# A change to a kernel

A Trainium2 kernel in raw Bass. Each change is traced through the code before it is run; then its result is given, and at the end why.

## The inputs

From the reference program:

~~~python
kernel_name = 'mk_cond_seq_d2_seqx_r4_045e4b'
~~~

The reference program's inputs, by name, type and shape:

~~~text
x: float32 [32, 256, 256]
cond_256: float32 [32, 64]
L0_cond_norm_w: float32 [256, 64]
L0_cond_up_w: float32 [2048, 256]
L0_cond_down_w: float32 [256, 1024]
L1_cond_Wd: float32 [128, 256]
L1_cond_bd: float32 [128]
L1_cond_Wu: float32 [256, 128]
L1_cond_bu: float32 [256]
L1_cond_Wdd: float32 [32768, 64]
L1_cond_bdd: float32 [32768]
L1_cond_Wdu: float32 [32768, 64]
L1_cond_bdu: float32 [32768]
~~~

## The kernel

This version passes the check below. Parts that the changes do not touch are left out, as marked.

~~~python
from contextlib import ExitStack
import concourse.bass as bass
from concourse import mybir
F32 = mybir.dt.float32
F16 = mybir.dt.float16
BF16 = mybir.dt.bfloat16
I32 = mybir.dt.int32
ALU = mybir.AluOpType
ACT = mybir.ActivationFunctionType
AX = mybir.AxisListType
P = 128
B, S, D = 32, 256, 256
C = 64
FF = 1024
BN = 128
TPB = S // P
NT = B * TPB
KD = D // P
JF = FF // P
NC = FF // 512
DELTA_SCALE = 0.1
RMS_EPS = 1e-6
QUANT_EPS = 1e-5
QMAX = 127.0
ROUND = 1.5 * 2.0 ** 23
RSQRT_GUESS = float(0x5F3759DF)
GCH = 16
BCH = 8
CHUNK = GCH * P
NGC = P // GCH
NBK = P // BCH
NGEN = 2 * NGC
GENERATED = 2 * NGEN
POOL_COLS = 1152
POOL_PIECES = 4
U_SCALE = 256.0
W_SCALE = 256.0
C_SCALE = 16.0
A_SCALE = 256.0
XT_SLOTS = 2
XN_SLOTS = 4
QT_SLOTS = 3
AM_SLOTS = 8
X1_SLOTS = 24
X1N_SLOTS = 4
X1T_SLOTS = 3
AD_SLOTS = 3
OUT_SLOTS = 3
N_BASE = 4
N_SMALL = 2
N_NEWTON = 11
IDLE_FIRST = 6
IDLE_SECOND = 4
LAST_T = NT - 1
LAST_B = B - 1
LAST_ORDER = (1, 0)
HALF = FF // 2
PIECE = HALF // 2
DOWN = 3
FIRST = 4
CHUNK_STEP = [FIRST + q for q in range(NGEN)]
def adapter_step(b):
    return max(2 * b + 7, CHUNK_STEP[-1] + 4 + (4 * b + 2) // 3)
ADAPT = [adapter_step(b) for b in range(B)]
def adapter_splits(s):
    return [b for b in range(B) if (min(ADAPT[b] - 2, NT - 4 + b - (B - 4)) if b < LAST_B else NT - 2) == s]
def scales(s):
    return [b for b in range(3, B) if 2 * b - 2 == s]
def downs(s, c):
    late = {(4, 1): [0], (5, 0): [1], (5, 1): [2]}
    return late.get((s, c), [s - DOWN] if c == 0 and s - DOWN >= 3 else [])
def residuals(s):
    return {4: [0], 5: [1]}.get(s, [s - DOWN] if s - DOWN >= 3 else [])
def chunk(s, lag):
    return [q for q in range(NGEN) if CHUNK_STEP[q] + lag == s]
def sequences(s, lead):
    return [b for b in range(B) if ADAPT[b] - lead == s]
def outputs(s):
    return sequences(s, -1)
def split_tiles(s):
    return [t for t in range(NT) if max(ADAPT[t // TPB] - 4 + t % TPB, t + DOWN) == s]
def after(engine, semaphore, count):
    if count > 0:
        engine.wait_ge(semaphore, count)
def build(nc, xT, xn, condT, norm_wT, up_wT, down_wT, WdT, bd, WuT, bu, WddT, bddT, WduT, bduT, out):
    with ExitStack() as ctx:
        def sb(name, shape, dt):
            return ctx.enter_context(nc.sbuf_tensor(name, shape, dt))
        def sem(name):
            return ctx.enter_context(nc.semaphore(name))
        ones = sb("ones", [P, P], F32)
        zero = sb("zero", [P, 1], F32)
        threehalf = sb("threehalf", [P, TPB], F32)
        warm = sb("warm", [P, 1], F32)
        cond2 = sb("cond2", [P, B], F32)
        cdiag_hi = sb("cdiag_hi", [P, 2, B], F16)
        cdiag_lo = sb("cdiag_lo", [P, 2, B], F16)
        scaleT = sb("scaleT", [P, KD, B], F32)
        stage = sb("stage", [P, 2, CHUNK], F32)
        wsplit = sb("wsplit", [P, 2, 2, CHUNK], F16)
        up_hi = sb("up_hi", [P, NC, KD, 2, 512], F16)
        up_lo = sb("up_lo", [P, NC, KD, 2, 512], F16)
# ... lines 103 to 105 left out
        adapt = sb("adapt", [P, 2, B, 256], F32)
        raw_up = adapt[:, 1].rearrange("p b m -> p (b m)")[:, 0:NC * 2048].rearrange(
            "p (c k n) -> p c k n", c=NC, k=KD)
        bd_col = sb("bd_col", [P, 1], F32)
        bu_row = sb("bu_row", [P, D], F32)
        xT_s = sb("xT_s", [P, XT_SLOTS, KD, S], F32)
        xn_s = sb("xn_s", [P, XN_SLOTS, TPB, D], F32)
        xs_hi = sb("xs_hi", [P, 2, KD, S], F16)
        xs_lo = sb("xs_lo", [P, 2, KD, S], F16)
# ... lines 115 to 117 left out
        rms = sb("rms", [P, XN_SLOTS, TPB], F32)
        amax = sb("amax", [P, AM_SLOTS, 4], F32)
        gel = sb("gel", [P, NC, 512], F32)
        hid = sb("hid", [P, 2, FF], F32)
        qn = sb("qn", [P, 2, FF], BF16)
# ... lines 123 to 141 left out
        bank = [ctx.enter_context(nc.psum_tensor(f"bank{i}", [P, 512], F32)) for i in range(8)]
# ... lines 143 to 158 left out
        ld_cond = sem("ld_cond")
        ld_cond_again = sem("ld_cond_again")
# ... lines 161 to 165 left out
        ld_xT = [sem(f"ld_xT{i}") for i in range(XT_SLOTS)]
        ld_xn = [sem(f"ld_xn{i}") for i in range(XN_SLOTS)]
        const_ready = sem("const_ready")
        cdiag_ready = sem("cdiag_ready")
        scale_full = sem("scale_full")
        scale_ready = sem("scale_ready")
        up_hi_ready = sem("up_hi_ready")
        up_ready = sem("up_ready")
# ... lines 174 to 184 left out
        first_xs_hi = sem("first_xs_hi")
        xs_hi_done = sem("xs_hi_done")
        xs_done = sem("xs_done")
        sq_done = sem("sq_done")
        ms_done = sem("ms_done")
        guess_done = sem("guess_done")
        first_root = sem("first_root")
        newton = sem("newton")
        rms_done = sem("rms_done")
        u_full = sem("u_full")
        gelu_done = sem("gelu_done")
        hid_done = sem("hid_done")
# ... lines 197 to 201 left out
        qn_done = sem("qn_done")
# ... lines 203 to 233 left out
        stored = [sem(f"stored{i}") for i in range(OUT_SLOTS)]
        def u_banks(t, c):
            return (second_val[c], second_gate[c]) if t == 1 else (u_val[c], u_gate[c])
        def up_part(part, c, k):
            return part[:, c, k].rearrange("p v f -> p (v f)")
        def slot_count(n, slots):
            return 16 * (n // slots + 1)
        def ad_views(b, w):
            src = adapt[:, w, b, :].rearrange("p (x h m) -> p h x m", h=2, x=NBK)
            hi, lo = (part[:, w].rearrange("p (h x m) -> p h x m", h=2, x=NBK) for part in ad_parts(b))
            return src, hi, lo
        def ad_parts(b):
            if b >= B - 2:
                return late_ad_hi[:, b - B + 2], late_ad_lo[:, b - B + 2]
            return ad_hi[:, b % AD_SLOTS], ad_lo[:, b % AD_SLOTS]
        def mids(b):
            return (late_mid, late_mid_hi, late_mid_lo) if b in (B - 3, LAST_B) else (mid[:], mid_hi[:], mid_lo[:])
        block = ctx.enter_context(nc.Block())
        @block.sync
        def _(sp):
            def load_x(b):
                after(sp, xs_done, b - XT_SLOTS + 1)
                sp.dma_start(xT_s[:, b % XT_SLOTS], xT[b]).then_inc(ld_xT[b % XT_SLOTS], 16)
                after(sp, x1_done, (b - XN_SLOTS + 1) * TPB)
                sp.dma_start(xn_s[:, b % XN_SLOTS], xn[b]).then_inc(ld_xn[b % XN_SLOTS], 16)
            def load_chunk(q):
                after(sp, w_lo_v, q - 1)
                after(sp, w_lo_p, q - 1)
                src, at = (WddT, q) if q < NGC else (WduT, q - NGC)
                sp.dma_start(stage[:, q % 2, :], src[:, at * CHUNK:(at + 1) * CHUNK]).then_inc(ld_stage[q % 2], 16)
            def transpose_q(t):
                sp.wait_ge(qn_done, t + 1)
                after(sp, y_full, t - QT_SLOTS + 1)
                sp.sem_inc(turn)
                sp.dma_start(qT[:, t % QT_SLOTS], qn[:, t % 2], transpose=True).then_inc(qT_done[t % QT_SLOTS], 16)
            def transpose_x1(t):
                if t < LAST_T - 4:
                    sp.wait_ge(x1_lo_done, t + 1)
                else:
                    sp.wait_ge(late_lo_done, t - LAST_T + 5)
                after(sp, mid_full, t // TPB - X1T_SLOTS + 1)
                sp.sem_inc(turn)
                sp.dma_start(x1T[:, t // TPB % X1T_SLOTS, :, t % TPB], x1n[:, t % X1N_SLOTS].rearrange("p h d -> p (h d)"),
                             transpose=True).then_inc(x1T_done[t % X1N_SLOTS], 16)
            def store(b):
                sp.wait_ge(out_done, b + 1)
                sp.dma_start(out[b], out_s[:, b % OUT_SLOTS]).then_inc(stored[b % OUT_SLOTS], 16)
            def store_last():
                for n, i in enumerate(LAST_ORDER):
                    sp.wait_ge(out_done, LAST_B + 1 + n)
                    sp.dma_start(out[LAST_B, :, i], late_out[:, i]).then_inc(stored_last, 16)
            for n in range(NC * KD):
                sp.dma_start(raw_up[:, n // KD, n % KD], up_wT[:, n // KD, n % KD]).then_inc(ld_up[n], 16)
                if n == 0:
                    sp.dma_start(xT_s[:, 0], xT[0]).then_inc(ld_xT[0], 16)
            sp.dma_start(xn_s[:, 0], xn[0]).then_inc(ld_xn[0], 16)
            load_x(1)
            for i in range(2):
                part = slice(i * JF * D // 2, (i + 1) * JF * D // 2)
                sp.dma_start(raw_down[:, part], down_wT[:, part]).then_inc(ld_down[i], 16)
            load_x(2)
            for i, (w, b) in enumerate(((WdT, bddT), (WuT, bduT))):
# ... lines 296 to 323 left out
        def _(pool):
# ... lines 325 to 329 left out
            def low_part(q):
                pool.wait_ge(w_hi_p, q + 1)
                piece = POOL_COLS // POOL_PIECES
                for i in range(POOL_PIECES):
                    cols = slice(CHUNK - POOL_COLS + i * piece, CHUNK - POOL_COLS + (i + 1) * piece)
                    ins = nc.gpsimd.tensor_tensor(wsplit[:, q % 2, 1, cols], stage[:, q % 2, cols],
                                                  wsplit[:, q % 2, 0, cols], ALU.subtract)
                ins.then_inc(w_lo_p, 1)
            def rsqrt(b):
                nh, y, tmp = nwt[:, 1], nwt[:, 2], nwt[:, 3]
                pool.wait_ge(guess_done, b * 2 + 2)
                for n in range(3):
                    at = (b - 1) * N_NEWTON + 4 * n
                    if n:
                        pool.wait_ge(newton, at)
                    nc.gpsimd.tensor_tensor(tmp, y, y, ALU.mult).then_inc(newton, 1)
                    pool.wait_ge(newton, at + 1)
                    nc.gpsimd.tensor_tensor(tmp, tmp, nh, ALU.mult).then_inc(newton, 1)
                    pool.wait_ge(newton, at + 2)
                    nc.gpsimd.tensor_tensor(tmp, tmp, threehalf[:], ALU.add).then_inc(newton, 1)
                    pool.wait_ge(newton, at + 3)
                    if n < 2:
                        nc.gpsimd.tensor_tensor(y, y, tmp, ALU.mult).then_inc(newton, 1)
                    else:
                        after(pool, hid_done, (b - XN_SLOTS + 1) * TPB * NC)
                        nc.gpsimd.tensor_tensor(rms[:, b % XN_SLOTS], y, tmp, ALU.mult).then_inc(rms_done, 1)
            def dequantization(t):
                if t == 0:
                    pool.wait_ge(tern_ready, 1)
                pool.wait_ge(amax127_done, t + 1)
                a = amax[:, t % AM_SLOTS]
                nc.gpsimd.tensor_tensor(a[:, 3:4], a[:, 1:2], wsum[:, 1:2], ALU.mult).then_inc(deq_done, 1)
            def adapter_low(b):
                pool.wait_ge(ad_hi_done, b * 2 + 2)
                for w in range(2):
                    src, hi, lo = ad_views(b, w)
                    ins = nc.gpsimd.tensor_tensor(lo, src, hi, ALU.subtract)
                ins.then_inc(ad_done, 1)
            def identity():
                pool.wait_ge(const_ready, 5)
                for out_i in (ident, ident_b[:]):
                    nc.gpsimd.affine_select(out_i, ones[:], [[-1, P]], ALU.is_equal, 0.0, base=0, channel_multiplier=1
                                            ).then_inc(ident_ready, 1)
            def residual_low(t):
                pool.wait_ge(x1_hi_done, t + 1)
                parts = x1n[:, t % X1N_SLOTS]
                nc.gpsimd.tensor_tensor(parts[:, 1], x1[:, t % X1_SLOTS], parts[:, 0], ALU.subtract
                                        ).then_inc(late_lo_done, 1)
            def output_bias_last(i):
                pool.wait_ge(x1_done, LAST_T + i)
                nc.gpsimd.tensor_tensor(late_out[:, i], x1[:, (LAST_T - 1 + i) % X1_SLOTS], bu_row[:], ALU.add
                                        ).then_inc(outb_done, 1)
            def output_bias(b):
                if b == 0:
                    pool.wait_ge(ld_small, 16 * N_SMALL)
                pool.wait_ge(x1_done, b * TPB + TPB)
                after(pool, stored[b % OUT_SLOTS], 16 * (b // OUT_SLOTS))
                for i in range(TPB):
                    nc.gpsimd.tensor_tensor(out_s[:, b % OUT_SLOTS, i], x1[:, (b * TPB + i) % X1_SLOTS], bu_row[:], ALU.add
                                            ).then_inc(outb_done, 1)
            def base_sum():
                pool.wait_ge(ld_base, 16 * N_BASE)
                nc.gpsimd.tensor_scalar(bias_raw, bias_raw, DELTA_SCALE, None, ALU.mult).then_inc(base_ready, 1)
                pool.wait_ge(base_ready, 1)
                nc.gpsimd.tensor_tensor(base[:], base[:], bias_raw, ALU.add).then_inc(base_ready, 1)
                pool.wait_ge(base_ready, 2)
                nc.gpsimd.tensor_scalar(base[:], base[:], A_SCALE, None, ALU.mult).then_inc(base_ready, 1)
            def middle_low(b):
                pool.wait_ge(relu_done, b * 2 + 2)
                whole, hi, lo = mids(b)
                nc.gpsimd.tensor_tensor(lo, whole, hi, ALU.subtract).then_inc(mid_done, 1)
            rsqrt(1)
            base_sum()
            rsqrt(2)
            for t in range(FIRST - 2):
# ... lines 405 to 434 left out
        def _(act):
            def high_part(q):
                act.wait_ge(ld_stage[q % 2], slot_count(q, 2))
                after(act, gen_full, 2 * q - 2)
                first, rest = slice(CHUNK - POOL_COLS, CHUNK), slice(0, CHUNK - POOL_COLS)
                nc.scalar.activation(stage[:, q % 2, first], stage[:, q % 2, first], ACT.Copy, scale=W_SCALE
                                     ).then_inc(w_scaled, 1)
                nc.scalar.activation(wsplit[:, q % 2, 0, rest], stage[:, q % 2, rest], ACT.Copy, scale=W_SCALE
                                     ).then_inc(w_hi_v, 1)
                act.wait_ge(w_scaled, q + 1)
                nc.scalar.copy(wsplit[:, q % 2, 0, first], stage[:, q % 2, first]).then_inc(w_hi_p, 1)
            def scaled_high(b):
                act.wait_ge(scale_ready, 1)
                act.wait_ge(ld_xT[b % XT_SLOTS], slot_count(b, XT_SLOTS))
                after(act, u_full, (b - 1) * TPB * NC)
                for k in range(KD):
                    nc.scalar.activation(xs_hi[:, b % 2, k], xT_s[:, b % XT_SLOTS, k], ACT.Copy,
                                         scale=scaleT[:, k, b:b + 1]).then_inc(xs_hi_done, 1)
            def squares(b):
                after(act, sq_done, b * TPB)
                act.wait_ge(ld_xn[b % XN_SLOTS], slot_count(b, XN_SLOTS))
                after(act, ms_done, b - XN_SLOTS + 1)
                for i in range(TPB):
                    nc.scalar.activation(sq_junk[:, i], xn_s[:, b % XN_SLOTS, i], ACT.Square,
                                         accum_out=ssum[:, b % XN_SLOTS, i:i + 1]).then_inc(sq_done, 1)
            def gelu(t, c):
                if c == 0 and t % TPB == 0:
                    act.wait_ge(rms_done, t // TPB + 1)
                after(act, hid_done, (t - 1) * NC + c + 1)
                act.wait_ge(u_full, (c * TPB + t if t < TPB else t * NC + c) + 1)
                nc.scalar.activation(gel[:, c], u_banks(t, c)[1][:], ACT.Gelu,
                                     scale=rms[:, t // TPB % XN_SLOTS, t % TPB:t % TPB + 1]).then_inc(gelu_done, 1)
            def gelu_piece(i):
                after(act, hid_done, LAST_T * NC)
                act.wait_ge(u_full, LAST_T * NC + 2 + i)
                nc.scalar.activation(gel[:, 1, i * PIECE:(i + 1) * PIECE], piece_gate[i][:, 0:PIECE], ACT.Gelu,
                                     scale=rms[:, LAST_B % XN_SLOTS, LAST_T % TPB:LAST_T % TPB + 1]).then_inc(gelu_done, 1)
            def quantize(t):
                act.wait_ge(qscale_done, t + 1)
                part = hid[:, t % 2, 0:HALF] if t == LAST_T else hid[:, t % 2]
                nc.scalar.activation(part, part, ACT.Copy, bias=ROUND,
                                     scale=amax[:, t % AM_SLOTS, 2:3]).then_inc(q_done, 1)
            def quantized(t):
                act.wait_ge(q_done, t + 1)
                if t >= 2:
                    act.wait_ge(qT_done[(t - 2) % QT_SLOTS], slot_count(t - 2, QT_SLOTS))
                cols = slice(0, HALF if t == LAST_T else FF)
                nc.scalar.activation(qn[:, t % 2, cols], hid[:, t % 2, cols], ACT.Copy, bias=-ROUND).then_inc(qn_done, 1)
            def residual_high(t):
                act.wait_ge(x1_done, t + 1)
                if t >= X1N_SLOTS:
                    act.wait_ge(x1T_done[t % X1N_SLOTS], slot_count(t - X1N_SLOTS, X1N_SLOTS))
                nc.scalar.copy(x1n[:, t % X1N_SLOTS, 0], x1[:, t % X1_SLOTS]).then_inc(x1_hi_done, 1)
            def qT_evacuate():
                act.wait_ge(y_full, LAST_T - QT_SLOTS + 1)
                for i in range(2):
                    act.wait_ge(q_turned, 2 * i + 1)
                    nc.scalar.copy(qT[:, LAST_T % QT_SLOTS, 2 * i:2 * i + 2].rearrange("p f q -> p (f q)"),
                                   qT_ps[i][:, 0:2 * P]).then_inc(qT_a_done, 1)
            def x61_evacuate():
                act.wait_ge(mid_full, B - 2 - X1T_SLOTS + 1)
                act.wait_ge(x_turned, 1)
                nc.scalar.copy(x1T[:, (B - 2) % X1T_SLOTS, :, 1], x61_ps[:].rearrange("p (c q) -> p c q", q=P)
                               ).then_inc(x61T_done, 1)
            def x63_hi_evacuate():
                act.wait_ge(mid_full, LAST_B - X1T_SLOTS + 1)
                act.wait_ge(x_turned, 2)
                nc.scalar.copy(x1T[:, LAST_B % X1T_SLOTS, 0:KD, 1],
                               x63_hi_ps[:, 0:KD * P].rearrange("p (c q) -> p c q", q=P)).then_inc(x63T_hi_done, 1)
            def relu_last():
                act.wait_ge(mid_done, B - 2)
                act.wait_ge(o_full, B - 2)
                for n, i in enumerate(LAST_ORDER):
                    cols = slice(i * P, (i + 1) * P)
                    act.wait_ge(mid_full, LAST_B + 1 + n)
                    nc.scalar.activation(late_mid[:, cols], last_mid_ps[i][:, 0:P], ACT.Relu, bias=bd_col[:, 0:1],
                                         scale=1.0 / A_SCALE).then_inc(relu_done, 1)
            def relu(b):
                if b == 0:
                    act.wait_ge(ld_small, 16 * N_SMALL)
                act.wait_ge(mid_full, b + 1)
                if b < B - 3:
                    after(act, mid_done, b)
                    after(act, o_full, b)
                if b == B - 2:
                    act.wait_ge(mid_done, b - 1)
                    act.wait_ge(o_full, b - 1)
                for dst in mids(b)[0:2]:
                    nc.scalar.activation(dst, mid_ps[:, 0:S], ACT.Relu, bias=bd_col[:, 0:1],
                                         scale=1.0 / A_SCALE).then_inc(relu_done, 1)
            act.dma_start(cond2[0:C, :], condT).then_inc(ld_cond, 16)
            act.dma_start(normw, norm_wT).then_inc(ld_cond, 16)
            act.dma_start(cond2[C:2 * C, :], condT).then_inc(ld_cond_again, 16)
            act.wait_ge(const_ready, 2)
            nc.scalar.activation(warm[:], zero[:], ACT.Gelu)
            def absolute_sum(i):
                part = slice(i * JF * D // 2, (i + 1) * JF * D // 2)
                act.wait_ge(ld_down[i], 16)
                nc.scalar.activation(tern[:].rearrange("p j d -> p (j d)")[:, part], raw_down[:, part], ACT.Abs,
                                     accum_out=wsum[:, 3 * i:3 * i + 1]).then_inc(absum_ready, 1)
            for n in range(NC * KD):
                act.wait_ge(ld_up[n], 16)
                nc.scalar.activation(up_part(up_hi, n // KD, n % KD), raw_up[:, n // KD, n % KD], ACT.Copy, scale=U_SCALE
                                     ).then_inc(up_hi_ready, 1)
            squares(0)
            scaled_high(1)
            squares(1)
            gelu(0, 0)
            absolute_sum(0)
            gelu(0, 1)
            gelu(1, 0)
            gelu(1, 1)
            squares(2)
            gelu(2, 0)
            quantize(0)
            quantized(0)
            gelu(2, 1)
            absolute_sum(1)
            scaled_high(2)
            gelu(3, 0)
            quantize(1)
            quantized(1)
            gelu(3, 1)
            quantize(2)
            quantized(2)
            squares(3)
            for s in range(FIRST, NT):
                for b in sequences(s, -1):
                    relu(b)
                gelu(s, 0)
                quantize(s - 1)
                if s < LAST_T:
                    for t in split_tiles(s):
                        residual_high(t)
                if s == LAST_T:
                    gelu_piece(0)
                quantized(s - 1)
                if s < LAST_T:
                    gelu(s, 1)
                for q in chunk(s, 0):
                    high_part(q)
# ... lines 576 to 593 left out
        def _(dve):
            dve.wait_ge(scale_full, 1)
            nc.vector.tensor_scalar(scaleT[:], mid_ps[:, 0:KD * B].rearrange("p (k b) -> p k b", k=KD),
                                    1.0, None, ALU.add).then_inc(scale_ready, 1)
            def first_scaled_high():
                dve.wait_ge(scale_ready, 1)
                dve.wait_ge(ld_xT[0], 16)
                for k in range(KD):
                    nc.vector.tensor_scalar(xs_hi[:, 0, k], xT_s[:, 0, k], scaleT[:, k, 0:1], None, ALU.mult
                                            ).then_inc(first_xs_hi, 1)
            def split_cond():
                dve.wait_ge(ld_cond, 16 * 2)
                dve.wait_ge(ld_cond_again, 16)
                dve.wait_ge(const_ready, 4)
                for half in range(2):
                    rows = slice(half * C, (half + 1) * C)
                    nc.vector.tensor_scalar(cdiag_hi[rows, half], cond2[rows], C_SCALE, None, ALU.mult
                                            ).then_inc(cdiag_ready, 1)
                for half in range(2):
                    rows = slice(half * C, (half + 1) * C)
                    dve.wait_ge(cdiag_ready, half + 1)
                    nc.vector.scalar_tensor_tensor(out=cdiag_lo[rows, half], in0=cond2[rows], scalar=C_SCALE,
                                                   in1=cdiag_hi[rows, half], op0=ALU.mult, op1=ALU.subtract
                                                   ).then_inc(cdiag_ready, 1)
            def low_part(q):
                cols = slice(0, CHUNK - POOL_COLS)
                dve.wait_ge(w_hi_v, q + 1)
                nc.vector.scalar_tensor_tensor(out=wsplit[:, q % 2, 1, cols], in0=stage[:, q % 2, cols], scalar=W_SCALE,
                                               in1=wsplit[:, q % 2, 0, cols], op0=ALU.mult, op1=ALU.subtract
                                               ).then_inc(w_lo_v, 1)
            def evacuate(q, n):
# ... lines 625 to 629 left out
                nc.vector.scalar_tensor_tensor(
# ... lines 631 to 634 left out
                    op0=ALU.mult, op1=ALU.add).then_inc(gen_done, 1)
            def ternary_first():
                dve.wait_ge(absum_full, 1)
                nc.vector.tensor_scalar(wsum[:, 1:2], sum_ps, 1.0 / (D * FF), QUANT_EPS, ALU.mult, ALU.max
                                        ).then_inc(tern_ready, 1)
                dve.wait_ge(tern_ready, 1)
                nc.vector.reciprocal(wsum[:, 2:3], wsum[:, 1:2]).then_inc(tern_ready, 1)
                dve.wait_ge(tern_ready, 2)
                nc.vector.tensor_scalar(raw_down, raw_down, wsum[:, 2:3], ROUND, ALU.mult, ALU.add
                                        ).then_inc(tern_ready, 1)
            def ternary_second():
                dve.wait_ge(tern_ready, 3)
                nc.vector.tensor_scalar(raw_down, raw_down, ROUND + 1.0, ROUND - 1.0, ALU.min, ALU.max
                                        ).then_inc(tern_ready, 1)
            def ternary_third():
                dve.wait_ge(tern_ready, 4)
                nc.vector.tensor_scalar(tern[:].rearrange("p j d -> p (j d)"), raw_down, ROUND, None,
                                        ALU.subtract).then_inc(tern_ready, 1)
            def scaled_low(b):
                if b == 0:
                    dve.wait_ge(first_xs_hi, KD)
                else:
                    dve.wait_ge(xs_hi_done, b * KD)
                for k in range(KD):
                    ins = nc.vector.scalar_tensor_tensor(
                        out=xs_lo[:, b % 2, k], in0=xT_s[:, b % XT_SLOTS, k], scalar=scaleT[:, k, b:b + 1],
                        in1=xs_hi[:, b % 2, k], op0=ALU.mult, op1=ALU.subtract)
                ins.then_inc(xs_done, 1)
            def rsqrt_guess(b):
                dve.wait_ge(sq_done, b * TPB + TPB)
                after(dve, rms_done, b)
                nc.vector.tensor_scalar(nwt[:, 0], ssum[:, b % XN_SLOTS], U_SCALE ** 2 / D, RMS_EPS * U_SCALE ** 2,
                                        ALU.mult, ALU.add).then_inc(ms_done, 1)
                dve.wait_ge(ms_done, b + 1)
                nc.vector.tensor_scalar(nwt[:, 2].bitcast(I32), nwt[:, 0].bitcast(I32), -0.5, RSQRT_GUESS,
                                        ALU.mult, ALU.add).then_inc(guess_done, 1)
                nc.vector.tensor_scalar(nwt[:, 1], nwt[:, 0], -0.5, None, ALU.mult).then_inc(guess_done, 1)
            def gate(t, c):
                dve.wait_ge(gelu_done, t * NC + c + 1)
                if c == 0:
                    after(dve, qn_done, t - 1)
                nc.vector.scalar_tensor_tensor(
                    out=hid[:, t % 2, c * 512:(c + 1) * 512], in0=u_banks(t, c)[0][:],
                    scalar=rms[:, t // TPB % XN_SLOTS, t % TPB:t % TPB + 1], in1=gel[:, c],
                    op0=ALU.mult, op1=ALU.mult).then_inc(hid_done, 1)
            def quant_scale(t):
                a = amax[:, t % AM_SLOTS]
                dve.wait_ge(hid_done, t * NC + NC)
                nc.vector.tensor_reduce(a[:, 0:1], hid[:, t % 2], AX.X, ALU.max, apply_absolute_value=True
                                        ).then_inc(amax_done, 1)
                dve.wait_ge(amax_done, t + 1)
                nc.vector.tensor_scalar(a[:, 1:2], a[:, 0:1], QUANT_EPS, 1.0 / QMAX, ALU.max, ALU.mult
                                        ).then_inc(amax127_done, 1)
                dve.wait_ge(amax127_done, t + 1)
                nc.vector.reciprocal(a[:, 2:3], a[:, 1:2]).then_inc(qscale_done, 1)
            def gate_piece(i):
                dve.wait_ge(gelu_done, LAST_T * NC + 2 + i)
                cols = slice(HALF + i * PIECE, HALF + (i + 1) * PIECE)
                nc.vector.scalar_tensor_tensor(
                    out=hid[:, LAST_T % 2, cols], in0=piece_val[i][:, 0:PIECE],
                    scalar=rms[:, LAST_B % XN_SLOTS, LAST_T % TPB:LAST_T % TPB + 1], in1=gel[:, 1, i * PIECE:(i + 1) * PIECE],
                    op0=ALU.mult, op1=ALU.mult).then_inc(hid_done, 1)
            def maximum_second():
                cols = slice(HALF, HALF + PIECE)
                a = amax[:, LAST_T % AM_SLOTS]
                dve.wait_ge(hid_done, LAST_T * NC + 2)
                dve.wait_ge(amax_done, LAST_T + 2)
                nc.vector.tensor_reduce(a[:, 1:2], hid[:, LAST_T % 2, cols], AX.X, ALU.max, apply_absolute_value=True
                                        ).then_inc(amax_done, 1)
                dve.wait_ge(amax_done, LAST_T + 3)
                nc.vector.tensor_tensor(a[:, 0:1], a[:, 0:1], a[:, 1:2], ALU.max).then_inc(amax_done, 1)
            def maximum_first():
                dve.wait_ge(hid_done, LAST_T * NC + 1)
                a = amax[:, LAST_T % AM_SLOTS]
                nc.vector.tensor_reduce(a[:, 0:1], hid[:, LAST_T % 2, 0:HALF], AX.X, ALU.max, apply_absolute_value=True
                                        ).then_inc(amax_done, 1)
                dve.wait_ge(amax_done, LAST_T + 1)
                nc.vector.tensor_scalar(a[:, 0:1], a[:, 0:1], QUANT_EPS, None, ALU.max).then_inc(amax_done, 1)
# ... lines 713 to 730 left out
            def residual_high_last():
                dve.wait_ge(x1_done, LAST_T + 1)
                dve.wait_ge(x1T_done[LAST_T % X1N_SLOTS], slot_count(LAST_T - X1N_SLOTS, X1N_SLOTS))
                nc.vector.tensor_copy(x1n[:, LAST_T % X1N_SLOTS, 0], x1[:, LAST_T % X1_SLOTS]).then_inc(last_x1_hi_done, 1)
            def qT_evacuate():
                dve.wait_ge(y_full, LAST_T - QT_SLOTS + 1)
                for i in range(2):
                    dve.wait_ge(q_turned, 2 * i + 2)
                    nc.vector.tensor_copy(qT[:, LAST_T % QT_SLOTS, 4 + 2 * i:6 + 2 * i].rearrange("p f q -> p (f q)"),
                                          qT_ps[2 + i][:, 0:2 * P]).then_inc(qT_v_done, 1)
            def x63_lo_evacuate():
                dve.wait_ge(mid_full, LAST_B - X1T_SLOTS + 1)
                dve.wait_ge(x_turned, 3)
                nc.vector.tensor_copy(x1T[:, LAST_B % X1T_SLOTS, KD:2 * KD, 1],
                                      x63_lo_ps[:, 0:KD * P].rearrange("p (c q) -> p c q", q=P)).then_inc(x63T_lo_done, 1)
            def x62_evacuate():
                dve.wait_ge(x_turned, 4)
                nc.vector.tensor_copy(x1T[:, LAST_B % X1T_SLOTS, :, 0], x62_ps[:].rearrange("p (c q) -> p c q", q=P)
                                      ).then_inc(x62T_done, 1)
# ... lines 750 to 758 left out
            def total_last():
                for n, i in enumerate(LAST_ORDER):
                    dve.wait_ge(o_full, LAST_B + 1 + n)
                    dve.wait_ge(outb_done, LAST_B * TPB + n + 1)
                    nc.vector.scalar_tensor_tensor(out=late_out[:, i], in0=last_out_ps[i][:, 0:D], scalar=1.0 / A_SCALE,
                                                   in1=late_out[:, i], op0=ALU.mult, op1=ALU.add).then_inc(out_done, 1)
            def residual(t):
                dve.wait_ge(y_full, t + 1)
                dve.wait_ge(deq_done, t + 1)
                after(dve, outb_done, t - X1_SLOTS + 1)
                after(dve, x1_lo_done, t - X1_SLOTS + 1)
                nc.vector.scalar_tensor_tensor(
                    out=x1[:, t % X1_SLOTS], in0=(late_y_ps if t == LAST_T - 1 else y_ps)[:, 0:D], scalar=amax[:, t % AM_SLOTS, 3:4],
                    in1=xn_s[:, t // TPB % XN_SLOTS, t % TPB], op0=ALU.mult, op1=ALU.add).then_inc(x1_done, 1)
            def residual_low(t):
                if t < LAST_T:
                    dve.wait_ge(x1_hi_done, t + 1)
                else:
                    dve.wait_ge(last_x1_hi_done, 1)
                parts = x1n[:, t % X1N_SLOTS]
                nc.vector.tensor_tensor(parts[:, 1], x1[:, t % X1_SLOTS], parts[:, 0], ALU.subtract
                                        ).then_inc(x1_lo_done, 1)
            def adapter_high(b):
                if b < B - 2:
                    after(dve, o_full, b - AD_SLOTS + 1)
                if b == 0:
                    dve.wait_ge(gen_done, GENERATED)
                for w in range(2):
                    src, hi, _ = ad_views(b, w)
                    nc.vector.tensor_scalar(hi, src, 1.0, None, ALU.mult).then_inc(ad_hi_done, 1)
            def total(b):
                dve.wait_ge(o_full, b + 1)
                dve.wait_ge(outb_done, b * TPB + TPB)
                o = out_s[:, b % OUT_SLOTS].rearrange("p t d -> p (t d)")
                nc.vector.scalar_tensor_tensor(out=o, in0=out_ps[b % 2][:], scalar=1.0 / A_SCALE,
                                               in1=o, op0=ALU.mult, op1=ALU.add).then_inc(out_done, 1)
# ... lines 795 to 811 left out
            for n in range(NC * KD):
                c, k = n // KD, n % KD
                dve.wait_ge(up_hi_ready, n + 1)
                nc.vector.scalar_tensor_tensor(out=up_part(up_lo, c, k), in0=raw_up[:, c, k], scalar=U_SCALE,
                                               in1=up_part(up_hi, c, k), op0=ALU.mult, op1=ALU.subtract
                                               ).then_inc(up_ready, 1)
            rsqrt_guess(0)
            rsqrt_first()
            scaled_low(1)
            rsqrt_guess(1)
            gate(0, 0)
            gate(0, 1)
            gate(1, 0)
            quant_scale(0)
            gate(1, 1)
            gate(2, 0)
            rsqrt_guess(2)
            quant_scale(1)
            gate(2, 1)
            split_cond()
            quant_scale(2)
            gate(3, 0)
            scaled_low(2)
            ternary_first()
            gate(3, 1)
            ternary_second()
            ternary_third()
# ... lines 839 to 888 left out
        def _(pe):
            def idle(n):
                for _ in range(n):
                    nc.tensor.matmul(out_ps[0][:, 0:P], ones[:], ones[:], start=True, stop=True)
            pe.wait_ge(const_ready, 5)
            idle(IDLE_FIRST)
            pe.wait_ge(ld_cond, 16 * 2)
            for k in range(KD):
                ins = nc.tensor.matmul(mid_ps[:, k * B:(k + 1) * B], normw[:, k * P:(k + 1) * P], cond2[0:C, :],
                                       start=True, stop=True)
            ins.then_inc(scale_full, 1)
            idle(IDLE_SECOND)
            pe.wait_ge(scale_ready, 1)
            def up_first(c):
                for t in range(TPB):
                    cols = slice(t * P, (t + 1) * P)
                    for k in range(KD):
                        if t == 0:
                            pe.wait_ge(up_hi_ready, c * KD + k + 1)
                        if t == 0 and c == 0:
                            pe.wait_ge(first_xs_hi, k + 1)
                        for n, a in enumerate((xs_hi, xs_lo)):
                            if t == 0 and c == 0 and k == 0 and n == 1:
                                pe.wait_ge(xs_done, 1)
                            for v, dst in enumerate(u_banks(t, c)):
                                nc.tensor.matmul(dst[:], a[:, 0, k, cols], up_hi[:, c, k, v, :],
                                                 start=(k == 0 and n == 0), stop=False)
                for t in range(TPB):
                    cols = slice(t * P, (t + 1) * P)
                    for k in range(KD):
                        if t == 0:
                            pe.wait_ge(up_ready, c * KD + k + 1)
                        for v, dst in enumerate(u_banks(t, c)):
                            ins = nc.tensor.matmul(dst[:], xs_hi[:, 0, k, cols], up_lo[:, c, k, v, :],
                                                   start=False, stop=(k == KD - 1))
                    ins.then_inc(u_full, 1)
            def up(t, c):
                held = 0 if t == 2 else t - 1
                pe.wait_ge(gelu_done, held * NC + c + 1)
                pe.wait_ge(hid_done, held * NC + c + 1)
                if t % TPB == 0 and c == 0:
                    pe.wait_ge(xs_hi_done, t // TPB * KD)
                cols = slice(t % TPB * P, (t % TPB + 1) * P)
                for k in range(KD):
                    passes = ((xs_hi, up_hi), (xs_hi, up_lo), (xs_lo, up_hi))
                    for n, (a, w) in enumerate(passes):
                        if t % TPB == 0 and c == 0 and k == 0 and a is xs_lo:
                            pe.wait_ge(xs_done, t // TPB + 1)
                        for v, dst in enumerate(u_banks(t, c)):
                            ins = nc.tensor.matmul(dst[:], a[:, t // TPB % 2, k, cols], w[:, c, k, v, :],
                                                   start=(k == 0 and n == 0), stop=(k == KD - 1 and n == 2))
                ins.then_inc(u_full, 1)
            def down(t):
                if t == 0:
# ... lines 943 to 984 left out
            def x_transpose(t, dst, parts):
                for c, part in enumerate(parts):
                    for k in range(KD):
                        at = (c * KD + k) * P
                        ins = nc.tensor.matmul(dst[:, at:at + P], x1n[:, t % X1N_SLOTS, part, k * P:(k + 1) * P], ident,
                                               start=True, stop=True)
                ins.then_inc(x_turned, 1)
# ... lines 992 to 1059 left out
                    ins.then_inc(o_full, 1)
            for s in range(NT):
                if s < TPB:
                    up_first(s)
                    continue
                up(s, 0)
                if s == 3:
                    pe.wait_ge(hid_done, NC + 1)
                    pe.wait_ge(absum_ready, 2)
                    nc.tensor.matmul(sum_ps, ones[:], wsum[:, 0:1], start=True, stop=False)
                    nc.tensor.matmul(sum_ps, ones[:], wsum[:, 3:4], start=False, stop=True).then_inc(absum_full, 1)
                for t in downs(s, 0):
                    down(t)
# ... lines 1073 to 1105 left out
def kernel(x, cond_256, L0_cond_norm_w, L0_cond_up_w, L0_cond_down_w, L1_cond_Wd, L1_cond_bd, L1_cond_Wu,
# ... lines 1107 to 1129 left out
    args = [nc.dram_tensor(f"in_{n}", a.shape, F32, kind="ExternalInput").ap() for n, a in arrays.items()]
    args.append(nc.dram_tensor("out_0", (B, P, TPB, D), F32, kind="ExternalOutput").ap())
# ... lines 1132 to 1135 left out
~~~

## The check

Each version is built for the chip and then run in the instruction-level simulator with its race detector on. The run must end, and the outputs must be finite and agree with the reference within bounds. A version can fail by a data race, a semaphore race, a deadlock, NaN or inf, wrong values, a read of memory that it has not written, or a refusal by the build. The simulator fills memory that was never written with NaN and refuses most reads of bytes that still belong to an earlier tile.

## Change 1, to the kernel above

~~~diff
--- before.py
+++ after.py
@@ -41,7 +41,7 @@
 XN_SLOTS = 4
 QT_SLOTS = 3
 AM_SLOTS = 8
-X1_SLOTS = 24
+X1_SLOTS = 22
 X1N_SLOTS = 4
 X1T_SLOTS = 3
 AD_SLOTS = 3
@@ -49,8 +49,8 @@
 N_BASE = 4
 N_SMALL = 2
 N_NEWTON = 11
-IDLE_FIRST = 6
-IDLE_SECOND = 4
+IDLE_FIRST = 8
+IDLE_SECOND = 7
 LAST_T = NT - 1
 LAST_B = B - 1
 LAST_ORDER = (1, 0)
@@ -58,7 +58,7 @@
 PIECE = HALF // 2
 DOWN = 3
 FIRST = 4
-CHUNK_STEP = [FIRST + q for q in range(NGEN)]
+CHUNK_STEP = [FIRST + 1 + q for q in range(NGEN)]
 def adapter_step(b):
     return max(2 * b + 7, CHUNK_STEP[-1] + 4 + (4 * b + 2) // 3)
 ADAPT = [adapter_step(b) for b in range(B)]
@@ -93,6 +93,7 @@
         threehalf = sb("threehalf", [P, TPB], F32)
         warm = sb("warm", [P, 1], F32)
         cond2 = sb("cond2", [P, B], F32)
+        cond16 = sb("cond16", [P, B], F32)
         cdiag_hi = sb("cdiag_hi", [P, 2, B], F16)
         cdiag_lo = sb("cdiag_lo", [P, 2, B], F16)
         scaleT = sb("scaleT", [P, KD, B], F32)
@@ -106,6 +107,9 @@
         adapt = sb("adapt", [P, 2, B, 256], F32)
         raw_up = adapt[:, 1].rearrange("p b m -> p (b m)")[:, 0:NC * 2048].rearrange(
             "p (c k n) -> p c k n", c=NC, k=KD)
+        early = adapt[:, 1].rearrange("p b m -> p (b m)")[:, NC * 2048:]
+        second_gel = early[:, 0:FF].rearrange("p (c f) -> p c f", c=NC)
+        early_hid = [early[:, FF:2 * FF], early[:, 2 * FF:3 * FF]]
         bd_col = sb("bd_col", [P, 1], F32)
         bu_row = sb("bu_row", [P, D], F32)
         xT_s = sb("xT_s", [P, XT_SLOTS, KD, S], F32)
@@ -166,6 +170,7 @@
         ld_xT = [sem(f"ld_xT{i}") for i in range(XT_SLOTS)]
         ld_xn = [sem(f"ld_xn{i}") for i in range(XN_SLOTS)]
         const_ready = sem("const_ready")
+        cond16_ready = sem("cond16_ready")
         cdiag_ready = sem("cdiag_ready")
         scale_full = sem("scale_full")
         scale_ready = sem("scale_ready")
@@ -234,6 +239,10 @@
         stored = [sem(f"stored{i}") for i in range(OUT_SLOTS)]
         def u_banks(t, c):
             return (second_val[c], second_gate[c]) if t == 1 else (u_val[c], u_gate[c])
+        def gel_of(t, c):
+            return second_gel[:, c] if t == 1 else gel[:, c]
+        def hid_of(t):
+            return early_hid[t - 2] if t in (2, 3) else hid[:, t % 2]
         def up_part(part, c, k):
             return part[:, c, k].rearrange("p v f -> p (v f)")
         def slot_count(n, slots):
@@ -282,10 +291,9 @@
                 for n, i in enumerate(LAST_ORDER):
                     sp.wait_ge(out_done, LAST_B + 1 + n)
                     sp.dma_start(out[LAST_B, :, i], late_out[:, i]).then_inc(stored_last, 16)
+            sp.dma_start(cond2[0:C, :], condT).then_inc(ld_cond, 16)
             for n in range(NC * KD):
                 sp.dma_start(raw_up[:, n // KD, n % KD], up_wT[:, n // KD, n % KD]).then_inc(ld_up[n], 16)
-                if n == 0:
-                    sp.dma_start(xT_s[:, 0], xT[0]).then_inc(ld_xT[0], 16)
             sp.dma_start(xn_s[:, 0], xn[0]).then_inc(ld_xn[0], 16)
             load_x(1)
             for i in range(2):
@@ -394,10 +402,27 @@
                 nc.gpsimd.tensor_tensor(base[:], base[:], bias_raw, ALU.add).then_inc(base_ready, 1)
                 pool.wait_ge(base_ready, 2)
                 nc.gpsimd.tensor_scalar(base[:], base[:], A_SCALE, None, ALU.mult).then_inc(base_ready, 1)
+            def split_cond():
+                pool.wait_ge(ld_cond, 16 * 2)
+                pool.wait_ge(ld_cond_again, 16)
+                nc.gpsimd.tensor_scalar(cond16[:], cond2[:], C_SCALE, None, ALU.mult).then_inc(cond16_ready, 1)
+                pool.wait_ge(const_ready, 4)
+                pool.wait_ge(cond16_ready, 1)
+                for half in range(2):
+                    rows = slice(half * C, (half + 1) * C)
+                    nc.gpsimd.tensor_scalar(cdiag_hi[rows, half], cond16[rows], 1.0, None, ALU.mult
+                                            ).then_inc(cdiag_ready, 1)
+                pool.wait_ge(cdiag_ready, 2)
+                for half in range(2):
+                    rows = slice(half * C, (half + 1) * C)
+                    nc.gpsimd.tensor_tensor(cdiag_lo[rows, half], cond16[rows], cdiag_hi[rows, half], ALU.subtract
+                                            ).then_inc(cdiag_ready, 1)
+                pool.wait_ge(cdiag_ready, 4)
             def middle_low(b):
                 pool.wait_ge(relu_done, b * 2 + 2)
                 whole, hi, lo = mids(b)
                 nc.gpsimd.tensor_tensor(lo, whole, hi, ALU.subtract).then_inc(mid_done, 1)
+            split_cond()
             rsqrt(1)
             base_sum()
             rsqrt(2)
@@ -460,9 +485,11 @@
             def gelu(t, c):
                 if c == 0 and t % TPB == 0:
                     act.wait_ge(rms_done, t // TPB + 1)
-                after(act, hid_done, (t - 1) * NC + c + 1)
+                held = 0 if t == 2 else t - 1
+                if t != 1:
+                    after(act, hid_done, held * NC + c + 1)
                 act.wait_ge(u_full, (c * TPB + t if t < TPB else t * NC + c) + 1)
-                nc.scalar.activation(gel[:, c], u_banks(t, c)[1][:], ACT.Gelu,
+                nc.scalar.activation(gel_of(t, c), u_banks(t, c)[1][:], ACT.Gelu,
                                      scale=rms[:, t // TPB % XN_SLOTS, t % TPB:t % TPB + 1]).then_inc(gelu_done, 1)
             def gelu_piece(i):
                 after(act, hid_done, LAST_T * NC)
@@ -471,7 +498,7 @@
                                      scale=rms[:, LAST_B % XN_SLOTS, LAST_T % TPB:LAST_T % TPB + 1]).then_inc(gelu_done, 1)
             def quantize(t):
                 act.wait_ge(qscale_done, t + 1)
-                part = hid[:, t % 2, 0:HALF] if t == LAST_T else hid[:, t % 2]
+                part = hid_of(t)[:, 0:HALF] if t == LAST_T else hid_of(t)
                 nc.scalar.activation(part, part, ACT.Copy, bias=ROUND,
                                      scale=amax[:, t % AM_SLOTS, 2:3]).then_inc(q_done, 1)
             def quantized(t):
@@ -479,7 +506,7 @@
                 if t >= 2:
                     act.wait_ge(qT_done[(t - 2) % QT_SLOTS], slot_count(t - 2, QT_SLOTS))
                 cols = slice(0, HALF if t == LAST_T else FF)
-                nc.scalar.activation(qn[:, t % 2, cols], hid[:, t % 2, cols], ACT.Copy, bias=-ROUND).then_inc(qn_done, 1)
+                nc.scalar.activation(qn[:, t % 2, cols], hid_of(t)[:, cols], ACT.Copy, bias=-ROUND).then_inc(qn_done, 1)
             def residual_high(t):
                 act.wait_ge(x1_done, t + 1)
                 if t >= X1N_SLOTS:
@@ -522,8 +549,8 @@
                 for dst in mids(b)[0:2]:
                     nc.scalar.activation(dst, mid_ps[:, 0:S], ACT.Relu, bias=bd_col[:, 0:1],
                                          scale=1.0 / A_SCALE).then_inc(relu_done, 1)
-            act.dma_start(cond2[0:C, :], condT).then_inc(ld_cond, 16)
             act.dma_start(normw, norm_wT).then_inc(ld_cond, 16)
+            act.dma_start(xT_s[:, 0], xT[0]).then_inc(ld_xT[0], 16)
             act.dma_start(cond2[C:2 * C, :], condT).then_inc(ld_cond_again, 16)
             act.wait_ge(const_ready, 2)
             nc.scalar.activation(warm[:], zero[:], ACT.Gelu)
@@ -540,28 +567,30 @@
             scaled_high(1)
             squares(1)
             gelu(0, 0)
-            absolute_sum(0)
             gelu(0, 1)
             gelu(1, 0)
             gelu(1, 1)
-            squares(2)
+            absolute_sum(0)
+            absolute_sum(1)
             gelu(2, 0)
             quantize(0)
             quantized(0)
             gelu(2, 1)
-            absolute_sum(1)
             scaled_high(2)
+            squares(2)
             gelu(3, 0)
             quantize(1)
             quantized(1)
             gelu(3, 1)
             quantize(2)
             quantized(2)
-            squares(3)
             for s in range(FIRST, NT):
                 for b in sequences(s, -1):
                     relu(b)
                 gelu(s, 0)
+                if s == FIRST:
+                    gelu(s, 1)
+                    squares(3)
                 quantize(s - 1)
                 if s < LAST_T:
                     for t in split_tiles(s):
@@ -569,7 +598,7 @@
                 if s == LAST_T:
                     gelu_piece(0)
                 quantized(s - 1)
-                if s < LAST_T:
+                if FIRST < s < LAST_T:
                     gelu(s, 1)
                 for q in chunk(s, 0):
                     high_part(q)
@@ -601,20 +630,6 @@
                 for k in range(KD):
                     nc.vector.tensor_scalar(xs_hi[:, 0, k], xT_s[:, 0, k], scaleT[:, k, 0:1], None, ALU.mult
                                             ).then_inc(first_xs_hi, 1)
-            def split_cond():
-                dve.wait_ge(ld_cond, 16 * 2)
-                dve.wait_ge(ld_cond_again, 16)
-                dve.wait_ge(const_ready, 4)
-                for half in range(2):
-                    rows = slice(half * C, (half + 1) * C)
-                    nc.vector.tensor_scalar(cdiag_hi[rows, half], cond2[rows], C_SCALE, None, ALU.mult
-                                            ).then_inc(cdiag_ready, 1)
-                for half in range(2):
-                    rows = slice(half * C, (half + 1) * C)
-                    dve.wait_ge(cdiag_ready, half + 1)
-                    nc.vector.scalar_tensor_tensor(out=cdiag_lo[rows, half], in0=cond2[rows], scalar=C_SCALE,
-                                                   in1=cdiag_hi[rows, half], op0=ALU.mult, op1=ALU.subtract
-                                                   ).then_inc(cdiag_ready, 1)
             def low_part(q):
                 cols = slice(0, CHUNK - POOL_COLS)
                 dve.wait_ge(w_hi_v, q + 1)
@@ -671,16 +686,16 @@
                 nc.vector.tensor_scalar(nwt[:, 1], nwt[:, 0], -0.5, None, ALU.mult).then_inc(guess_done, 1)
             def gate(t, c):
                 dve.wait_ge(gelu_done, t * NC + c + 1)
-                if c == 0:
-                    after(dve, qn_done, t - 1)
+                if c == 0 and t >= 4:
+                    after(dve, qn_done, t - 1 if t >= 6 else t - 3)
                 nc.vector.scalar_tensor_tensor(
-                    out=hid[:, t % 2, c * 512:(c + 1) * 512], in0=u_banks(t, c)[0][:],
-                    scalar=rms[:, t // TPB % XN_SLOTS, t % TPB:t % TPB + 1], in1=gel[:, c],
+                    out=hid_of(t)[:, c * 512:(c + 1) * 512], in0=u_banks(t, c)[0][:],
+                    scalar=rms[:, t // TPB % XN_SLOTS, t % TPB:t % TPB + 1], in1=gel_of(t, c),
                     op0=ALU.mult, op1=ALU.mult).then_inc(hid_done, 1)
             def quant_scale(t):
                 a = amax[:, t % AM_SLOTS]
                 dve.wait_ge(hid_done, t * NC + NC)
-                nc.vector.tensor_reduce(a[:, 0:1], hid[:, t % 2], AX.X, ALU.max, apply_absolute_value=True
+                nc.vector.tensor_reduce(a[:, 0:1], hid_of(t), AX.X, ALU.max, apply_absolute_value=True
                                         ).then_inc(amax_done, 1)
                 dve.wait_ge(amax_done, t + 1)
                 nc.vector.tensor_scalar(a[:, 1:2], a[:, 0:1], QUANT_EPS, 1.0 / QMAX, ALU.max, ALU.mult
@@ -821,18 +836,17 @@
             rsqrt_guess(1)
             gate(0, 0)
             gate(0, 1)
+            quant_scale(0)
             gate(1, 0)
-            quant_scale(0)
             gate(1, 1)
             gate(2, 0)
-            rsqrt_guess(2)
             quant_scale(1)
             gate(2, 1)
-            split_cond()
+            ternary_first()
+            gate(3, 0)
+            rsqrt_guess(2)
+            scaled_low(2)
             quant_scale(2)
-            gate(3, 0)
-            scaled_low(2)
-            ternary_first()
             gate(3, 1)
             ternary_second()
             ternary_third()
@@ -899,29 +913,26 @@
             ins.then_inc(scale_full, 1)
             idle(IDLE_SECOND)
             pe.wait_ge(scale_ready, 1)
-            def up_first(c):
-                for t in range(TPB):
-                    cols = slice(t * P, (t + 1) * P)
-                    for k in range(KD):
-                        if t == 0:
-                            pe.wait_ge(up_hi_ready, c * KD + k + 1)
-                        if t == 0 and c == 0:
-                            pe.wait_ge(first_xs_hi, k + 1)
-                        for n, a in enumerate((xs_hi, xs_lo)):
-                            if t == 0 and c == 0 and k == 0 and n == 1:
-                                pe.wait_ge(xs_done, 1)
-                            for v, dst in enumerate(u_banks(t, c)):
-                                nc.tensor.matmul(dst[:], a[:, 0, k, cols], up_hi[:, c, k, v, :],
-                                                 start=(k == 0 and n == 0), stop=False)
-                for t in range(TPB):
-                    cols = slice(t * P, (t + 1) * P)
-                    for k in range(KD):
-                        if t == 0:
-                            pe.wait_ge(up_ready, c * KD + k + 1)
+            def up_first(t, c):
+                cols = slice(t * P, (t + 1) * P)
+                for k in range(KD):
+                    if t == 0:
+                        pe.wait_ge(up_hi_ready, c * KD + k + 1)
+                    if t == 0 and c == 0:
+                        pe.wait_ge(first_xs_hi, k + 1)
+                    for n, a in enumerate((xs_hi, xs_lo)):
+                        if t == 0 and c == 0 and k == 0 and n == 1:
+                            pe.wait_ge(xs_done, 1)
                         for v, dst in enumerate(u_banks(t, c)):
-                            ins = nc.tensor.matmul(dst[:], xs_hi[:, 0, k, cols], up_lo[:, c, k, v, :],
-                                                   start=False, stop=(k == KD - 1))
-                    ins.then_inc(u_full, 1)
+                            nc.tensor.matmul(dst[:], a[:, 0, k, cols], up_hi[:, c, k, v, :],
+                                             start=(k == 0 and n == 0), stop=False)
+                for k in range(KD):
+                    if t == 0:
+                        pe.wait_ge(up_ready, c * KD + k + 1)
+                    for v, dst in enumerate(u_banks(t, c)):
+                        ins = nc.tensor.matmul(dst[:], xs_hi[:, 0, k, cols], up_lo[:, c, k, v, :],
+                                               start=False, stop=(k == KD - 1))
+                ins.then_inc(u_full, 1)
             def up(t, c):
                 held = 0 if t == 2 else t - 1
                 pe.wait_ge(gelu_done, held * NC + c + 1)
@@ -1060,7 +1071,8 @@
                     ins.then_inc(o_full, 1)
             for s in range(NT):
                 if s < TPB:
-                    up_first(s)
+                    up_first(0, s)
+                    up_first(1, s)
                     continue
                 up(s, 0)
                 if s == 3:
~~~

### Trace

1. Hunks in order.
 - `X1_SLOTS` 24 to 22; `IDLE_*` grow; `CHUNK_STEP` starts at 5, so `ADAPT` moves.
 - `cond16` (128 B per partition) and semaphore `cond16_ready` are added.
 - `early` names the upper half of `adapt[:, 1]` and holds `second_gel` and `early_hid`, reached through `gel_of` and `hid_of`.
 - SP takes the load of `cond2[0:C]`; ACT takes the load of `xT[0]`.
 - `split_cond` moves from DVE to Pool.
 - `gelu`, `quantize`, `quantized`, `gate` and `quant_scale` use the new buffers, `gelu` and `gate` with altered waits.
 - The opening order on ACT and DVE changes; `gelu(4, 1)` and `squares(3)` move ahead of `quantize(3)`.
 - `up_first(t, c)` now finishes one tile before the next.

2. Space and bounds. `adapt[:, 1]` has 32*256 = 8192 columns and `raw_up` takes 2*2048 = 4096. `second_gel` is 4096..5119, and `early_hid` is 5120..6143 and 6144..7167. All are inside and apart from `raw_up`. SBUF gains 128 B, and x1 should shrink by 2*1024 B if its declaration, left out, follows `X1_SLOTS`. Placement of `raw_down`, `sq_junk`, `normw`, `bias_raw` is left out; overlap with `early` cannot be read here.

3. Loads. `ld_cond` gets 16 from SP and 16 from ACT. Can 32 be met with one load missing? The total is exactly 32, so partial counts of both cannot satisfy `pe.wait_ge(ld_cond, 16 * 2)` or Pool's. The Trainium skill warns about two DMAs sharing a semaphore when a partial sum is awaited; none is here. For `ld_xT[0]`, `load_x(2)` on SP first waits `xs_done` 1. That comes after `scaled_low(0)`, itself behind `first_xs_hi` and `dve.wait_ge(ld_xT[0], 16)`. The second load therefore cannot feed the first wait.

4. `split_cond` on Pool. `cond16` is written after all of `cond2` has landed, and read after `cond16_ready` 1. The high halves follow `const_ready` 4, and the low halves follow `cdiag_ready` 2. Increments still total 4, all SBUF operands, with fp32-to-fp16 writes like those of `adapter_low`. Could Pool block on constants that come later? DVE's printed body starts with `scale_full`, and PE reaches that only past `const_ready` 5, so the constants precede it. Whoever sets them is in left-out lines, but ACT and PE need them at their own start. `generate`'s wait is left out; the final count is unchanged.

5. PE opening. Order is (0,0), (1,0), (0,1), (1,1), giving `u_full` 1, 2, 3, 4. `gelu` awaits `c * TPB + t + 1`: 1 for (0,0), 3 for (0,1), 2 for (1,0), 4 for (1,1). These match. Tile 1 has no own weight waits, yet it follows tile 0's waits for the same c on the same engine. Each bank starts with `start` at k=0, n=0 and goes on with `start=False`; tiles 0 and 1 use separate banks.

6. Gelu buffers. `gelu(1, c)` waits for no `hid_done`: is its target free? It is `second_gel`, first use. `gelu(2, 0)` writes `gel[:, 0]` after `hid_done` 1, i.e. gate(0,0), and `gelu(2, 1)` after 2, gate(0,1). DVE's hid order is 00, 01, 10, 11, 20, 21, 30, 31, so the counts name the right gates. t=3 has held 2: `hid_done` 5 and 6, right. t=4 gives 7 and 8.

7. Hid buffers.
 - t=2, 3 take `early_hid` with no earlier tile.
 - gate(4,0) overwrites `hid[:, 0]`, last read by `quantized(0)`: awaits `qn_done` 1.
 - gate(5,0) overwrites tile 1's: awaits 2.
 - gate(6,0) overwrites tile 4's: awaits 5.
 - A middle trip, t=30, awaits 29, covering tile 28.
 - The dropped waits at t=2, 3 guarded only the old slots. `qn[:, t % 2]` keeps its own `qT_done` wait in `quantized`.

8. When is `early` overwritten? Generated w=1 data comes from q=8 on, at step 13 or later. By then DVE has passed gate(6,0) with `qn_done` 5, which covers ACT's reads of tiles 2 and 3; `second_gel` is read by DVE at gate(1,*), which DVE's own wait for `hid_done` 4 in `quant_scale(1)` covers. Lines of `evacuate` are partly left out, but this bound is wide.

9. Opening deadlock trace.
 - gate(0,*), `quant_scale(0)` and gate(1,*) need gelu of tiles 0 and 1.
 - ACT runs the two `absolute_sum` calls; they await `ld_down`, issued by SP before `load_x(2)`, so nothing blocks them.
 - `gelu(2, 0)` needs `rms_done` 2 from Pool `rsqrt(1)`, which needs `guess_done` 4; DVE does `rsqrt_guess(1)` before gate(0,0).
 - gate(2,0) gives `hid_done` 5, releasing `up(3, 0)`; PE then awaits `hid_done` 3 and `absum_ready` 2 and raises `absum_full`.
 - DVE's `ternary_first` now comes before gate(3,0): does the sum need gate(3,0)? No; only up to `hid_done` 5.
 - `rsqrt_guess(2)` needs `sq_done` 6; ACT does `squares(2)` before `gelu(3, 0)`, which gate(3,0) has already awaited.
 - `scaled_low(2)` needs `scaled_high(2)`, earlier still on ACT.
 - `quantize(2)` awaits `quant_scale(2)`, which DVE reaches without `gelu(3, 1)`. No cycle.

10. Step 4 on ACT. `gelu(4, 1)` before `quantize(3)` needs `hid_done` 8 (gate(3,1), pre-loop) and `u_full` 10. `up(4, 1)` needs `gelu_done` 8 and `hid_done` 8. `downs(4, 0)` is empty, and `down(0)` needs only `quantized(0)` and the ternary weights as far as printed. `squares(3)` awaits `sq_done` 6 and xn slot 3. `FIRST < s` prevents a second `gelu(4, 1)`.

11. x1 ring and shifted steps. `ADAPT[0]` = 20+4+0 = 24, `ADAPT[1]` = 26, `ADAPT[26]` = 59, `ADAPT[31]` = 69. residual(22), at step 25, awaits `outb_done` 1 and `x1_lo_done` 1. Tile 0 is split at step 20. `output_bias(0)` needs `ld_small` 32 and `x1_done` 2 plus Pool's program order, which is left out. Could Pool be held at step 25 by work behind residual(22)? `relu(0)` is first in ACT's step 25 and `middle_low(0)` follows it, neither needing residual(22) in the printed lines. Slack in general is 25+2b-`ADAPT[b]`: 1, 1, 2, 3 for b = 0..3, and it then grows on the whole. Before the change it was 4 at b=0. Thin but positive; Pool's and DVE's order within a step cannot be read.

12. The shift of `CHUNK_STEP` also moves SP's `load_chunk` calls, which are left out; the printed `high_part`, at lag 0, starts at step 5 and takes every q once, and `adapter_high(0)` keeps its distance from the last chunk.

13. Weighing. No printed line shows a fault. The riskiest new access is gate(5,0) overwriting `hid[:, 1]` on the shorter wait, closed by `after(dve, qn_done, t - 1 if t >= 6 else t - 3)`, which gives 2, the count of tile 1's last reader. What remains is a deadlock through the smaller x1 ring or hidden aliasing. The forecast is a pass.

Verdict before the run: it passes the check (chance of passing: 73 in 100).

### Result

The version passed the check.

## Why change 1 passed

A near version failed with a data race:

~~~text
RaceCondition: Serialization hazard (Pool instruction with Q7 core 0 reading SBUF partitions 64-79 then Pool instruction with Q7 core 4 reading SBUF partitions 64-79): the earlier instruction is Pool instruction #15 and engine Pool is only synchronized with Pool instructions through #13 when the current instruction issues; two Q7 cores both reading, or both writing, the same 16 SBUF partitions at the same time can corrupt data and hang the Pool engine (seen on trn2 hardware). Make the Pool engine wait for the earlier instruction's completion before it issues the current one.
Earlier instruction:
[cut]
~~~

From that version to this one:

~~~diff
--- before.py
+++ after.py
@@ -418,4 +418,5 @@
                     nc.gpsimd.tensor_tensor(cdiag_lo[rows, half], cond16[rows], cdiag_hi[rows, half], ALU.subtract
                                             ).then_inc(cdiag_ready, 1)
+                pool.wait_ge(cdiag_ready, 4)
             def middle_low(b):
                 pool.wait_ge(relu_done, b * 2 + 2)
~~~

The place most easily broken is the end of Pool's new `split_cond`. Its last instruction, the `cdiag_lo` subtraction with `half` 1, starts its operands at partition 64. The Q7 cores are counted from there, so core 0 reads 64-79. The next Pool work is `rsqrt(1)`; its first `tensor_tensor(tmp, y, y, ALU.mult)`, likely over all partitions from 0, has core 4 on 64-79. Its only prior wait, `guess_done`, counts DVE work and orders nothing on Pool.

`pool.wait_ge(cdiag_ready, 4)` holds Pool until both low halves have completed. The near version lacks only that line. Its message fits: earlier instruction #15 is the second low half, and #13, the last one synchronized, is the second high half, covered by `pool.wait_ge(cdiag_ready, 2)`. The later instruction is not named in the part shown, so the pairing is likely. Inside `split_cond`, the waits on `cond16_ready` 1 and `cdiag_ready` 2 order the stages, and the two halves of one stage touch different partitions.

The deciding rule comes from the message: two Q7 cores must not read, or write, the same 16 partitions at once. The Trainium skill supports the premise that consecutive Pool instructions are no barrier between cores. In the earlier kernel `split_cond` ran on DVE, and none of the printed Pool work there starts at partition 64.

On a chip. No chip run of this version is shown, and a pass in the simulator leaves that open.

The trace in hindsight. The forecast was right, but the deciding place was not reached: step 4 checks data order in `split_cond` and never mentions its closing wait on `cdiag_ready` 4, which serves no printed data dependency, only the core overlap. Step 13 accordingly omits this from the remaining risks. Step 1 is wrong on one point: `squares(3)` stood before the loop, already ahead of `quantize(3)`, and the change moves it later, behind `gelu(4, 0)` and `gelu(4, 1)`. The recounted `hid_done`, `qn_done`, `u_full` and ring figures hold. The pass settles, for the simulator, the doubts in steps 2 and 11 about hidden aliasing and the x1 ring. Steps 2, 4, 8, 10, 11 and 12 rested partly on left-out lines and mostly said so.

To carry over. When work on a partition range starting at 64 moves to Pool, map Q7 cores from each operand's start partition, and check that a completion wait separates it from the next full-range Pool instruction, even with no data dependency.
